# A change to a kernel

A Trainium2 kernel in raw Bass. Each change is traced through the code before it is run; then its result is given, and at the end why.

## The inputs

From the reference program:

~~~python
kernel_name = 'mk_pixart_resid_d2_seqx_r8_bb6ec2'
~~~

The reference program's inputs, by name, type and shape:

~~~text
x: float32 [32, 64, 128]
cond_1024: float32 [32, 128]
ctx_1024: float32 [32, 64, 128]
L0_xcond_W_attn: float32 [64, 256]
L0_xcond_b_attn: float32 [64]
L0_xcond_W_comb: float32 [128, 256]
L0_xcond_b_comb: float32 [128]
L0_xcond_W_ih: float32 [128, 128]
L0_xcond_b_ih: float32 [128]
L0_xcond_W_hh: float32 [128, 128]
L0_xcond_b_hh: float32 [128]
L0_xcond_W_out: float32 [128, 128]
L0_xcond_b_out: float32 [128]
L0_ffn_router_w: float32 [64, 128]
L0_ffn_e_bias: float32 [64]
L0_ffn_Wg: float32 [64, 128, 64]
L0_ffn_Wu: float32 [64, 128, 64]
L0_ffn_Wd: float32 [64, 64, 128]
L0_ffn_SWg: float32 [128, 128]
L0_ffn_SWu: float32 [128, 128]
L0_ffn_SWd: float32 [128, 128]
L1_xcond_attn1_wq: float32 [128, 1024]
L1_xcond_attn1_wk: float32 [128, 1024]
L1_xcond_attn1_wv: float32 [128, 1024]
L1_xcond_attn1_wo: float32 [1024, 128]
L1_xcond_attn1_bo: float32 [128]
L1_xcond_attn2_wq: float32 [128, 1024]
L1_xcond_attn2_wk: float32 [128, 1024]
L1_xcond_attn2_wv: float32 [128, 1024]
L1_xcond_attn2_wo: float32 [1024, 128]
L1_xcond_attn2_bo: float32 [128]
L1_xcond_ff_w1: float32 [128, 1024]
L1_xcond_ff_b1: float32 [1024]
L1_xcond_ff_w2: float32 [512, 128]
L1_xcond_ff_b2: float32 [128]
L1_xcond_norm1_w: float32 [128, 256]
L1_xcond_norm1_b: float32 [256]
L1_xcond_norm2_w: float32 [128, 256]
L1_xcond_norm2_b: float32 [256]
L1_xcond_norm3_w: float32 [128, 256]
L1_xcond_norm3_b: float32 [256]
L1_ffn_weight: float32 [128, 128]
L1_ffn_disha: float32 [64, 128]
~~~

## The kernel

This version passes the check below. Parts that the changes do not touch are left out, as marked.

~~~python
from contextlib import ExitStack
import concourse.bass as bass
from concourse import mybir
F32 = mybir.dt.float32
F16 = mybir.dt.float16
ALU = mybir.AluOpType
ACT = mybir.ActivationFunctionType
# ... lines 8 to 13 stand in the diff
class Tally:
    def __init__(self, engine, sem, per):
        self.engine, self.sem, self.per = engine, sem, per
        self.base, self.n = 0, 0
    def round(self, k):
        assert self.n in (0, self.per), (self.n, self.per)
        self.base, self.n = k * self.per, 0
    def end(self):
        assert self.n == self.per, (self.n, self.per)
    def mark(self, ins):
        ins.then_inc(self.sem, 1)
        self.n += 1
    def settle(self, ins):
        self.mark(ins)
        self.engine.wait_ge(self.sem, self.base + self.n)
def build(nc, ins, out):
    B, T, D = ins["x"].shape
    L = ins["ctx_1024"].shape[1]
    E, _, I = ins["L0_ffn_Wg"].shape
    TL = P // B
    NT = T // TL
    CH = 4
    TPC = NT // CH
    SPC = T // CH
    CT = SPC * B
    PAIRS = E // 2
    NPAIR = B // 2
    G = 8
    GE = E // G
    TOPG = 4
    DH = 64
    H = ins["L1_xcond_attn1_wq"].shape[1] // DH
# ... lines 46 to 49 left out
    with ctx:
        def sb(name, shape, dt=F32):
            return ctx.enter_context(nc.sbuf_tensor(name, shape, dt))
        def sem(name):
            return ctx.enter_context(nc.semaphore(name))
        ident = sb("ident", [P, P])
        ident16 = sb("ident16", [P, P], F16)
        ones_row = sb("ones_row", [1, P])
        ebmask = sb("ebmask", [P, B])
        blockmask = sb("blockmask", [P, CT])
        tri = sb("tri", [P, G, G])
        upto = sb("upto", [P, P])
        same = sb("same", [P, P])
        consts = sb("consts", [P, 4])
        k_split, k_rsqrt, k_half, k_eps = (consts[:, i:i + 1] for i in range(4))
# ... lines 65 to 70 left out
        bout_row = sb("bout_row", [1, P])
        bcomb = sb("bcomb", [P, 1])
        b2col = sb("b2col", [P, 2])
        bh = sb("bh", [P, 1])
        ebias = sb("ebias", [P, E])
        dd = sb("dd", [P, P])
        w_eff = sb("w_eff", [P, P])
        w_attnT = sb("w_attnT", [P, 2, 2 * L])
        w_T = sb("w_T", [P, 4, P])
# ... lines 80 to 86 stand in the diff
        swg = sb("swg", [P, P])
        swu = sb("swu", [P, P])
        swd = sb("swd", [P, P])
        M = [sb(f"M{a}", [P, 2, H, P], F16) for a in range(2)]
# ... lines 91 to 101 left out
        cen = sb("cen", [P, NT, P])
        xnT = sb("xnT", [P, NT * P])
        xT = sb("xT", [P, B, T])
        wv32 = xT[:, :, :].rearrange("p (a b) t -> p a (b t)", a=2)
        Hc = sb("Hc", [P, SPC, B])
# ... lines 107 to 112 left out
        e_sb = sb("e_sb", [B, 2 * L])
        nmax = sb("nmax", [B, 1])
# ... lines 115 to 129 stand in the diff
        stats = sb("stats", [P, TPC, 6])
        mv = sb("mv", [P, TPC, 2])
        rstd = sb("rstd", [P, TPC])
        ez = sb("ez", [P, TPC, E])
        score = sb("score", [P, TPC, E])
        lanes, lanes2 = (t[:, :, :].rearrange("p n (a l) -> p (n a) l", l=16) for t in (ez, score))
        sfc = sb("sfc", [P, TPC, E])
        gtop = sb("gtop", [P, TPC, G, 8])
        gsum = sb("gsum", [P, TPC, G])
        gcmp = sb("gcmp", [P, 2, TPC, G * G])
# ... lines 140 to 146 left out
        coefT = sb("coefT", [P, CT], F16)
        thcb = sb("thcb", [P, 2, 2, CT])
        th, cbs = thcb[:, 0], thcb[:, 1]
        ctx_tok = thcb[:, :, :, :].rearrange("p a b (n d) -> p (a b n) d", d=P)
        ga = ex[:, 2, :]
        gu = ex[:, 3:5, :]
        hid = ex[:, 5:7, :]
# ... lines 154 to 157 left out
        def stream(x, gv, pp, po):
# ... lines 159 to 169 left out
            for name, n in (("st", 6), ("mv", 2), ("rstd", 1)):
                t[name] = sb(f"{x}_{name}_sb", [P, n])
            for name in ("amax", "asum"):
# ... lines 173 to 189 stand in the diff
            *(f"{x}_{y}" for x in "AB" for y in (
                "slices", "ctx_split", "x2_ps", "stats", "rstd", "norm", "nT_ps", "h32", "h_hi", "h_lo", "G_ps", "G_hi", "G_lo",
# ... lines 192 to 194 left out
        def apart(eng):
# ... lines 196 to 201 stand in the diff
        groups.append(("rnn_w_in", [(0, tr(raw_attn[:, 0:D])), (L, tr(raw_attn[:, 0:D])),
                                    (2 * L, tr(raw_attn[:, D:])), (3 * L, tr(raw_attn[:, D:]))],
# ... lines 204 to 208 left out
        for g in range(4):
            groups.append(("ctx_in", [(i * P, tr(ctx_tok[:, 4 * g + i, :])) for i in range(4)],
                           ctxT[:, g * 512:(g + 1) * 512], None))
# ... lines 212 to 218 stand in the diff
        N_RNN = len(groups)
# ... lines 220 to 224 left out
        for a in range(2):
            for g in range(4):
                heads = range(8 * (g // 2) + g % 2, 8 * (g // 2) + 8, 2)
# ... lines 228 to 265 stand in the diff
                for a in range(2):
# ... lines 267 to 274 left out
        def _(sp):
            xv = ins["x"].rearrange("b (n t) d -> t b n d", t=TL)
            for tl in range(TL):
                sp.dma_start(xtok[tl * B:(tl + 1) * B, :, :], xv[tl]).then_inc(s["x_in"], 16)
# ... lines 279 to 281 left out
            for a in range(2):
                for j, w in enumerate(("wq", "wk")):
                    sp.dma_start(raw_qk[:, 2 * a + j, :], ins[f"L1_xcond_attn{a + 1}_{w}"]).then_inc(s["qk_in"], 16)
            for a in range(2):
                sp.dma_start(wv32[:, a, :], ins[f"L1_xcond_attn{a + 1}_wv"]).then_inc(s["wv_in"], 16)
# ... lines 287 to 294 stand in the diff
                             ins["L0_ffn_Wd"].rearrange("(n a) i h -> a i n h", a=2)[a]).then_inc(s["moe_w_in"], 16)
            for a in range(2):
# ... lines 297 to 301 left out
                sp.dma_start(bo_row[a][:, :], ins[f"L1_xcond_attn{a + 1}_bo"].unsqueeze(0)).then_inc(s["att_w_in"], 16)
            sp.dma_start(w1[:, :], ins["L1_xcond_ff_w1"]).then_inc(s["att_w_in"], 16)
# ... lines 304 to 317 left out
        def _(pool):
            chain = [0]
            def settle(ins_):
                chain[0] += 1
                ins_.then_inc(s["pool_chain"], 1)
                pool.wait_ge(s["pool_chain"], chain[0])
# ... lines 324 to 328 left out
            settle(nc.gpsimd.affine_select(out=tri[:, :, :], in_=tri[:, :, :], compare_op=ALU.is_gt, fill=0.0, base=0,
# ... lines 330 to 336 stand in the diff
                for t2 in range(TL):
                    settle(nc.gpsimd.tensor_copy(same[r, t2 * B:(t2 + 1) * B], ident[r, r]))
# ... lines 339 to 378 left out
            pool.wait_ge(s["setup_ps"], N_RNN)
# ... lines 380 to 386 left out
            pool.wait_ge(s["wv_in"], 32)
# ... lines 388 to 412 stand in the diff
            pool.wait_ge(s["vbd_zero"], 2)
# ... lines 414 to 426 left out
                    tally.settle(nc.gpsimd.tensor_tensor(t["rstd"][:, :], t["mv"][:, 1:2], k_eps, ALU.add))
                    nc.gpsimd.tensor_tensor(t["rstd"][:, :], t["rstd"][:, :], k_rsqrt, ALU.pow)\
# ... lines 429 to 445 left out
        def _(act):
# ... lines 447 to 465 left out
            copy = nc.scalar.copy
# ... lines 467 to 471 left out
            def rnn_exp(t):
                act.wait_ge(s["nmax_ready"], t + 1)
                nc.scalar.activation(e_sb[:, :], bank(6)[0:B, 0:2 * L], ACT.Exp, bias=nmax[:, :],
# ... lines 475 to 533 stand in the diff
            def half(first, last):
                if first is not None:
# ... lines 536 to 538 left out
                    if a == 0:
                        nc.scalar.copy(t["x2s"][:, :], xT_f[:, bass.ts(pair, P)]).then_inc(s[f"{x}_slices"], 1)
                        nc.scalar.copy(t["ctx32"][:, :], ctxT[:, bass.ts(pair, P)])
                        nc.scalar.copy(t["c"][:, 0, :], ctxT[:, bass.ts(pair, P)]).then_inc(s[f"{x}_slices"], 1)
# ... lines 543 to 580 left out
        def _(dve):
            V = nc.vector
            chain = [0]
            def settle(ins_):
                chain[0] += 1
                ins_.then_inc(s["dve_setup"], 1)
                dve.wait_ge(s["dve_setup"], chain[0])
# ... lines 588 to 646 left out
            settle(V.tensor_tensor(bh[:, :], b2col[:, 0:1], b2col[:, 1:2], add))
            dve.wait_ge(s["norm_in"], 16 * 8)
# ... lines 649 to 656 stand in the diff
                    V.tensor_reduce(nmax[:, :], bank(6)[0:B, 0:L], AX_X, ALU.max, negate=True)\
                     .then_inc(s["nmax_ready"], 1)
                elif place == 1:
                    dve.wait_ge(s["exp_ready"], t + 1)
                    rt.settle(V.reciprocal(rsum[:, :], esum[:, :]))
# ... lines 662 to 695 stand in the diff
                    dve.wait_ge(s["pro_dve"], pt.base + pt.n)
                    apart(dve)
                    for t in range(TPC):
                        last = V.bn_aggr(mv[:, t, :], stats[:, t, :])
# ... lines 700 to 739 stand in the diff
                    dve.wait_ge(s["pro_dve"], pt.base + pt.n)
                    apart(dve)
# ... lines 742 to 793 stand in the diff
                settle(last)
# ... lines 795 to 900 left out
        def _(pe):
            mm = nc.tensor.matmul
            need = {"rnn_w_in": 16 * 15, "ctx_in": 32, "xn_ready": 1, "qk_in": 64,
                    "norm_in": 16 * 8}
            def setup(g):
                what, items, dst, after = groups[g]
# ... lines 907 to 914 stand in the diff
                    if item[0] == "t":
# ... lines 916 to 921 left out
# ... lines 922 to 994 stand in the diff
                mm(bank(2 + n % 2), b, xn2T[:, :], start=True, stop=True).then_inc(s["gu_ps"], 1)
                if n < PAIRS:
# ... lines 997 to 1032 stand in the diff
                    t, q = streams[x], 2 * i + a
                    small = bank(t["small"])
                    if a == 0:
# ... lines 1036 to 1038 left out
                        nc.tensor.transpose(small[:, 128:256], t["x2s"][:, :], ident[:, :]).then_inc(s[f"{x}_x2_ps"], 1)
                    pe.wait_ge(s[f"{x}_norm"], q + 1)
                    nc.tensor.transpose(small[:, 0:128], t["nrm"][:, :], ident[:, :]).then_inc(s[f"{x}_nT_ps"], 1)
                    src = t["h"] if a == 0 else t["c"]
# ... lines 1043 to 1045 left out
                    if last is not None:
                        _, i2, a2 = last
# ... lines 1048 to 1142 left out
~~~

## The check

Each version is built for the chip and then run in the instruction-level simulator with its race detector on. The run must end, and the outputs must be finite and agree with the reference within bounds. A version can fail by a data race, a semaphore race, a deadlock, NaN or inf, wrong values, a read of memory that it has not written, or a refusal by the build. The simulator fills memory that was never written with NaN and refuses most reads of bytes that still belong to an earlier tile.

## Change 1, to the kernel above

~~~diff
--- before.py
+++ after.py
@@ -8,6 +8,7 @@
 AX_X = mybir.AxisListType.X
 P = 128
 EPS = 1e-5
+HALVES = ((0, 0), (1, 0), (0, 1))
 SPLIT = 4097.0
 TAKEN = -3.0e38
 IDLE_GAPS = 4
@@ -80,7 +81,7 @@
         w_T2 = sb("w_T2", [P, 2 * P + B + E])
         w_outT, condT, w_routerT = w_T2[:, 0:P], w_T2[:, 2 * P:2 * P + B], w_T2[:, 2 * P + B:]
         ctxT = sb("ctxT", [P, B * L])
-        encC = sb("encC", [P, NPAIR, P])
+        encC = sb("encC", [P, 2, NPAIR, P], F16)
         wg = sb("wg", [P, E, I])
         wu = sb("wu", [P, E, I])
         wd = sb("wd", [P, PAIRS, P])
@@ -115,15 +116,15 @@
         esum = sb("esum", [B, 1])
         rsum = sb("rsum", [B, 1])
         diag = sb("diag", [B, B])
-        eb = sb("eb", [P, B])
+        eb = sb("eb", [P, 2, B], F16)
         comb = sb("comb", [P, B])
-        flags = sb("flags", [P, TPC])
-        incl = sb("incl", [P, TPC])
-        excl = sb("excl", [P, TPC])
-        carry = sb("carry", [P, 1])
+        flags = sb("flags", [P, NT])
+        incl = sb("incl", [P, NT])
+        excl = sb("excl", [P, NT])
         blocks = sb("blocks", [P, CT])
+        xn2_next = blocks
         bsum = sb("bsum", [P, 2, TPC])
-        keep = sb("keep", [P, TPC])
+        keep = sb("keep", [P, NT])
         x1c = ex[:, 0, :].rearrange("p (n d) -> p n d", d=P)
         xn2c = sb("xn2c", [P, TPC, P])
         xn2T = ex[:, 1, :]
@@ -173,17 +174,17 @@
                 t[name] = sb(f"{x}_{name}_sb", [P, 2, HP])
             t["small"] = 0 if x == "A" else 1
             return t
-        enc_f = encC[:, :, :].rearrange("p j d -> p (j d)")
+        enc_f = encC[:, :, :, :].rearrange("p x j d -> p (x j d)").bitcast(F32)
         streams = {"A": stream("A", wg_f, wd_f[:, 0:2048], wd_f[:, 2048:4096]),
                    "B": stream("B", wu_f, xnT, enc_f)}
         ps = ctx.enter_context(nc.psum_tensor("ps", [P, 8, 512], F32))
         s = {n: sem(n) for n in (
             "consts_ready", "waited_apart", "pick_ready", "x_in", "rnn_w_in", "ctx_in", "moe_w_in", "att_w_in", "qk_in", "norm_in", "out_stored",
             "setup_ps", "setup_dve", "setup_act", "split_hi", "dve_setup", "den0_ready", "den_ready", "xn_ready", "pool_chain", "exact_ready",
-            "xnc_ready", "logits_ready", "nmax_ready", "exp_ready", "diag_ready", "eT_ready", "eb_ready",
+            "xnc_ready", "logits_ready", "nmax_ready", "exp_ready", "diag_ready", "eT_ready", "eb_hi", "eb_lo",
             "comb_ps_ready", "comb_ready", "hn_ready", "h_ready", "rnn_dve",
             "wout_ps", "flags_ready", "cnt_ready", "stats_ready", "rstd_ready", "norm_ready", "tr_ready",
-            "x1T_ready", "xn2T_ready", "router_ps", "ez_ready", "coef_ready", "coefT_ps", "coefT_ready",
+            "x1T_ready", "xn2_next_ready", "xn2T_ready", "router_ps", "ez_ready", "coef_ready", "coefT_ps", "coefT_ready",
             "pro_dve", "gu_ps", "cb_ps", "th_ready", "cb_ready", "gu_ready", "hid_ready", "y_ready", "x2_ready",
             "unit_dve",
             "vbd_zero", "wv_in", "wv_split",
@@ -196,6 +197,7 @@
             eng.sem_inc(s["waited_apart"], 1)
         def bank(i):
             return ps[:, i, :]
+        COMB, ET, HN = (slice(2 * L + i * B, 2 * L + (i + 1) * B) for i in range(3))
         groups = []
         def tr(in_):
             return ("t", in_)
@@ -212,7 +214,7 @@
         for g in range(4):
             groups.append(("none", [(i * P, ("m", ctxT[:, (4 * g + i) * P:(4 * g + i + 1) * P], w_T[:, 1, :]))
                                     for i in range(4)],
-                           encC[:, 4 * g:4 * g + 4, :].rearrange("p a b -> p (a b)"), 3 + g))
+                           tuple(encC[:, x, 4 * g:4 * g + 4, :] for x in range(2)), 3 + g))
         for g in range(4):
             groups.append(("xn_ready", [(i * P, tr(xn[:, 4 * g + i, :])) for i in range(4)],
                            xnT[:, g * 512:(g + 1) * 512], None))
@@ -228,38 +230,61 @@
                 groups.append(("none", [((h % 8 // 2) * P, ("m", big[64 * (h % 2):64 * (h % 2) + 64, 2 * a, h // 2, :],
                                                        big[64 * (h % 2):64 * (h % 2) + 64, 2 * a + 1, h // 2, :]))
                                         for h in heads],
-                               (M[a], heads[0]), N_RNN + 8 - 1))
+                               tuple(M[a][:, x, heads[0]:heads[0] + 7:2, :] for x in range(2)), N_RNN + 8 - 1))
         n_norm = len(groups)
         groups.append(("norm_in", [(j * B, ("m", norm_w[:, j // 2, (j % 2) * P:(j % 2 + 1) * P], condT))
                                    for j in range(6)], ss[:, :, :].rearrange("p a b -> p (a b)"), 2))
         N_SETUP = len(groups)
+        def splits(g):
+            return isinstance(groups[g][2], tuple)
+        setup_sem = ["setup_dve" if g % 2 == 0 or splits(g) else "setup_act" for g in range(N_SETUP)]
+        setup_count = [setup_sem[:g + 1].count(setup_sem[g]) for g in range(N_SETUP)]
+        split_count = [sum(splits(i) for i in range(g + 1)) for g in range(N_SETUP)]
         def evacuated(eng, g):
-            eng.wait_ge(s["setup_act"] if g % 2 else s["setup_dve"], g // 2 + 1)
+            eng.wait_ge(s[setup_sem[g]], setup_count[g])
+        def all_evacuated(eng, g):
+            for name in ("setup_dve", "setup_act"):
+                if name in setup_sem[:g + 1]:
+                    eng.wait_ge(s[name], setup_sem[:g + 1].count(name))
         def width(items):
             last, what = items[-1]
             n = what[1].shape[0] if what[0] == "t" else what[2].shape[-1]
             return last + n
-        def splits(g):
-            return isinstance(groups[g][2], tuple)
         def evac_split(dve, g):
-            m, h0 = groups[g][2]
-            hi, lo = (m[:, x, h0:h0 + 7:2, :] for x in range(2))
+            hi, lo = groups[g][2]
             src = bank(g % 8).rearrange("p (a b) -> p a b", b=P)
             dve.wait_ge(s["setup_ps"], g + 1)
             nc.vector.tensor_copy(hi, src).then_inc(s["split_hi"], 1)
-            dve.wait_ge(s["split_hi"], g - N_RNN - 7)
-            nc.vector.tensor_tensor(lo, src, hi, ALU.subtract)\
-              .then_inc(s["setup_act"] if g % 2 else s["setup_dve"], 1)
+            dve.wait_ge(s["split_hi"], split_count[g])
+            nc.vector.tensor_tensor(lo, src, hi, ALU.subtract).then_inc(s[setup_sem[g]], 1)
         def evac(eng, copy, g):
-            need, items, dst, _ = groups[g]
+            dst = groups[g][2]
             eng.wait_ge(s["setup_ps"], g + 1)
-            copy(dst, bank(g % 8)[:, 0:width(items)]).then_inc(s["setup_act"] if g % 2 else s["setup_dve"], 1)
+            copy(dst, bank(g % 8)[:, 0:width(groups[g][1])]).then_inc(s[setup_sem[g]], 1)
         GAPS = IDLE_GAPS * SPC
-        PRO = {0: 0, 1: 1, 3: 2, 5: 3, 7: 4, 9: 5, 12: 6}
+        STOPS = {40: 0, 44: 1, 48: 2, 52: 3, 56: "sum", 57: "count", 58: "keep"}
+        PRO = {0: "project", 2: "residual", 3: "stats", 5: "norm", 6: "x1T", 8: "xn2T", 10: "router",
+               **{12 + i: ("route", i) for i in range(12)}, 25: "coefT"}
         UNITS = PAIRS + 1
-        U0, U1 = 13, 60
-        unit_gap = [U0 + (n * (U1 - U0)) // (UNITS - 1) for n in range(UNITS)]
-        units_at = {g: [n for n in range(UNITS) if unit_gap[n] == g] for g in range(GAPS + 4)}
+        U0 = 26
+        unit_gap = [U0 + 2 * min(n, PAIRS - 1) for n in range(UNITS)]
+        END_GAP = unit_gap[-1] + 5
+        def units_at(gap, m, tail, delay=0):
+            return [(chunk, n) for chunk, g in ((tail, gap + GAPS), (m, gap)) if chunk is not None
+                    for n in range(UNITS) if unit_gap[n] + delay == g]
+        def others(m, n):
+            if isinstance(m, int) and m == 0 and n < 2:
+                return None
+            return m * UNITS + n - (1 if n else 0)
+        def stages(eng, stage):
+            stage(0, None, None, True)
+            stage(1, 0, None, True)
+            with eng.Fori(0, CH - 2) as j:
+                stage(j + 2, j + 1, j, True)
+            stage(CH, CH - 1, CH - 2, False)
+            stage(CH + 1, None, CH - 1, False)
+        def gaps_of(m, tail):
+            return range(GAPS if m is not None or tail is None else END_GAP - GAPS + 1)
         ROUNDS = NPAIR // 2
         def turns(eng, half):
             def body(i, before):
@@ -287,8 +312,7 @@
             sp.dma_start(wg[:, :, :], ins["L0_ffn_Wg"].rearrange("e h i -> h e i")).then_inc(s["moe_w_in"], 16)
             for sbuf, name in ((swg, "L0_ffn_SWg"), (swu, "L0_ffn_SWu"), (swd, "L0_ffn_SWd")):
                 sp.dma_start(sbuf[:, :], ins[name]).then_inc(s["moe_w_in"], 16)
-            evacuated(sp, N_SETUP - 1)
-            evacuated(sp, N_SETUP - 2)
+            all_evacuated(sp, N_SETUP - 1)
             sp.dma_start(wu[:, :, :], ins["L0_ffn_Wu"].rearrange("e h i -> h e i")).then_inc(s["moe_w_in"], 16)
             for a in range(2):
                 sp.dma_start(wd[a * I:(a + 1) * I, :, :],
@@ -330,7 +354,7 @@
                                            pattern=[[1, G], [-1, G]], channel_multiplier=0))
             for i, v in enumerate((SPLIT, -0.5, 0.5, EPS)):
                 settle(nc.gpsimd.memset(consts[:, i:i + 1], v))
-            settle(nc.gpsimd.memset(carry[:, :], 0.0))
+            settle(nc.gpsimd.memset(eb[:, :, :], 0.0))
             settle(nc.gpsimd.memset(same[:, :], 0.0))
             for tl in range(TL):
                 r = slice(tl * B, (tl + 1) * B)
@@ -388,25 +412,27 @@
             settle(nc.gpsimd.tensor_copy(wv[:, :, 0, :], wv32))
             nc.gpsimd.tensor_tensor(wv[:, :, 1, :], wv32, wv[:, :, 0, :], ALU.subtract).then_inc(s["wv_split"], 1)
             pool.wait_ge(s["wv_split"], 1)
-            def stage(m):
-                t = Tally(pool, s["rstd_ready"], 2)
-                t.round(m)
-                pool.wait_ge(s["stats_ready"], m + 1)
-                t.settle(nc.gpsimd.tensor_tensor(rstd[:, :], mv[:, :, 1], k_eps.broadcast_to([P, TPC]), ALU.add))
-                t.mark(nc.gpsimd.tensor_tensor(rstd[:, :], rstd[:, :], k_rsqrt.broadcast_to([P, TPC]), ALU.pow))
-                for n in range(UNITS):
-                    done = m * UNITS + n
-                    pool.wait_ge(s["gu_ready"], done + 1)
-                    if n < PAIRS:
-                        pool.wait_ge(s["cb_ready"], m * PAIRS + n + 1)
-                    if n >= 2:
-                        pool.wait_ge(s["y_ready"], done - 1)
-                    other = cbs[:, n % 2, :] if n < PAIRS else k_half.broadcast_to([P, CT])
-                    nc.gpsimd.tensor_tensor(hid[:, n % 2, :], gu[:, n % 2, :], other, ALU.mult)\
-                      .then_inc(s["hid_ready"], 1)
-            stage(0)
-            with pool.Fori(0, CH - 1) as m:
-                stage(m + 1)
+            def unit(m, n):
+                done = m * UNITS + n
+                pool.wait_ge(s["gu_ready"], done + 1)
+                if n < PAIRS:
+                    pool.wait_ge(s["cb_ready"], m * PAIRS + n + 1)
+                if others(m, n) is not None:
+                    pool.wait_ge(s["y_ready"], others(m, n))
+                other = cbs[:, n % 2, :] if n < PAIRS else k_half.broadcast_to([P, CT])
+                nc.gpsimd.tensor_tensor(hid[:, n % 2, :], gu[:, n % 2, :], other, ALU.mult)\
+                  .then_inc(s["hid_ready"], 1)
+            def stage(k, m, tail, recur):
+                for gap in gaps_of(m, tail):
+                    if m is not None and PRO.get(gap) == "stats":
+                        t = Tally(pool, s["rstd_ready"], 2)
+                        t.round(m)
+                        pool.wait_ge(s["stats_ready"], m + 1)
+                        t.settle(nc.gpsimd.tensor_tensor(rstd[:, :], mv[:, :, 1], k_eps.broadcast_to([P, TPC]), ALU.add))
+                        t.mark(nc.gpsimd.tensor_tensor(rstd[:, :], rstd[:, :], k_rsqrt.broadcast_to([P, TPC]), ALU.pow))
+                    for chunk, n in units_at(gap, m, tail, 1):
+                        unit(chunk, n)
+            stages(pool, stage)
             pool.wait_ge(s["y_ready"], CH * UNITS)
             for x in "AB":
                 nc.gpsimd.memset(streams[x]["V"], 0.0).then_inc(s["vbd_zero"], 1)
@@ -475,59 +501,56 @@
                                      accum_out=esum[:, :]).then_inc(s["exp_ready"], 1)
             def rnn_tanh(t, st):
                 act.wait_ge(s["hn_ready"], t + 1)
-                nc.scalar.activation(Hc[:, st, :], bank(7)[:, 64:64 + B], ACT.Tanh, bias=bh[:, :])\
+                nc.scalar.activation(Hc[:, st, :], bank(6)[:, HN], ACT.Tanh, bias=bh[:, :])\
                   .then_inc(s["h_ready"], 1)
             def xn_chunk(k):
-                if not isinstance(k, int):
+                if not (isinstance(k, int) and k == 0):
                     act.wait_ge(s["hn_ready"], k * SPC)
                 nc.scalar.copy(xnc[:, :], xnT[:, bass.ds(k * CT, CT)]).then_inc(s["xnc_ready"], 1)
             def part(m, p):
-                if p == 3:
+                if p == "x1T":
                     act.wait_ge(s["tr_ready"], 2 * m + 1)
                     act.wait_ge(s["wv_split"], 1)
                     nc.scalar.copy(xT[:, :, bass.ds(m * SPC, SPC)].rearrange("p b t -> p t b"),
-                                   bank(1).rearrange("p (t b) -> p t b", b=B)).then_inc(s["x1T_ready"], 1)
-                elif p == 4:
+                                   bank(7).rearrange("p (t b) -> p t b", b=B)).then_inc(s["x1T_ready"], 1)
+                elif p == "router":
                     act.wait_ge(s["router_ps"], m + 1)
-                    nc.scalar.activation(ez[:, :, :], bank(0)[:, 0:TPC * E].rearrange("p (n e) -> p n e", e=E),
+                    nc.scalar.activation(ez[:, :, :], bank(7)[:, 0:TPC * E].rearrange("p (n e) -> p n e", e=E),
                                          ACT.Exp, scale=-1.0).then_inc(s["ez_ready"], 1)
-                elif p == 6:
+            def unit(m, n):
+                if n == 0:
                     act.wait_ge(s["coefT_ps"], m + 1)
-                    nc.scalar.copy(coefT[:, :], bank(4)[:, 0:256].bitcast(F16)).then_inc(s["coefT_ready"], 1)
-            def unit(m, n):
+                    if not (isinstance(m, int) and m == 0):
+                        act.wait_ge(s["cb_ps"], m * PAIRS)
+                    nc.scalar.copy(coefT[:, :], bank(7)[:, 0:256].bitcast(F16)).then_inc(s["coefT_ready"], 1)
                 done = m * UNITS + n
                 act.wait_ge(s["gu_ps"], done + 1)
-                if n >= 2:
-                    act.wait_ge(s["gu_ready"], done - 1)
+                if others(m, n) is not None:
+                    act.wait_ge(s["gu_ready"], others(m, n))
                 nc.scalar.activation(th[:, n % 2, :], bank(n % 2), ACT.Tanh, scale=0.5).then_inc(s["th_ready"], 1)
                 if n < PAIRS:
                     act.wait_ge(s["cb_ps"], m * PAIRS + n + 1)
-                    if n >= 2:
-                        act.wait_ge(s["hid_ready"], done - 1)
+                    if others(m, n) is not None:
+                        act.wait_ge(s["hid_ready"], others(m, n))
                     nc.scalar.copy(cbs[:, n % 2, :], bank(4)).then_inc(s["cb_ready"], 1)
-            def stage(k, m, recur):
+            def stage(k, m, tail, recur):
                 if recur:
                     xn_chunk(k)
-                for gap in range(GAPS):
+                for gap in gaps_of(m, tail):
                     st, place = divmod(gap, IDLE_GAPS)
                     if recur:
                         if place == 0:
                             rnn_exp(k * SPC + st)
                         elif place == 3:
                             rnn_tanh(k * SPC + st, st)
-                    if m is not None:
-                        if gap in PRO:
-                            part(m, PRO[gap])
-                        for n in units_at[gap]:
-                            unit(m, n)
+                    if m is not None and gap in PRO:
+                        part(m, PRO[gap])
+                    for chunk, n in units_at(gap, m, tail):
+                        unit(chunk, n)
             evacuated(act, 2)
             nc.scalar.copy(Hc[:, SPC - 1, :], condT).then_inc(s["h_ready"], 1)
-            evacuated(act, N_RNN - 1)
-            evacuated(act, N_RNN - 2)
-            stage(0, None, True)
-            with act.Fori(0, CH - 1) as m:
-                stage(m + 1, m, True)
-            stage(CH, CH - 1, False)
+            all_evacuated(act, N_RNN - 1)
+            stages(act, stage)
             act.wait_ge(s["x2_ready"], CH)
             act.wait_ge(s["vbd_zero"], 2)
             xT_f = xT[:, :, :].rearrange("p b t -> p (b t)")
@@ -649,8 +672,7 @@
             evacuated(dve, 2)
             settle(V.tensor_tensor(w_eff[:, :], w_T2[:, P:2 * P], dd[:, :], add))
             rt = Tally(dve, s["rnn_dve"], SPC)
-            pt = Tally(dve, s["pro_dve"], 84)
-            ut = Tally(dve, s["unit_dve"], UNITS)
+            pt = Tally(dve, s["pro_dve"], 76)
             def rnn(t, place):
                 if place == 0:
                     dve.wait_ge(s["logits_ready"], t + 1)
@@ -662,34 +684,42 @@
                     V.tensor_scalar(diag[:, :], ident[0:B, 0:B], rsum[:, :], 2.0, mul, mul)\
                      .then_inc(s["diag_ready"], 1)
                     dve.wait_ge(s["eT_ready"], t + 1)
-                    V.tensor_tensor(eb[:, :], bank(7)[:, 0:B], ebmask[:, :], mul).then_inc(s["eb_ready"], 1)
+                    V.tensor_tensor(eb[:, 0, :], bank(6)[:, ET], ebmask[:, :], mul).then_inc(s["eb_hi"], 1)
+                    dve.wait_ge(s["eb_hi"], t + 1)
+                    for a in range(2):
+                        r = slice(a * L, (a + 1) * L)
+                        V.tensor_tensor(eb[r, 1, a::2], bank(6)[r, ET][:, a::2], eb[r, 0, a::2], sub)\
+                         .then_inc(s["eb_lo"], 1)
                 elif place == 2:
                     dve.wait_ge(s["comb_ps_ready"], t + 1)
-                    V.tensor_scalar(comb[:, :], bank(6)[:, 128:128 + B], bcomb[:, :], 0.0, add, ALU.max)\
+                    V.tensor_scalar(comb[:, :], bank(6)[:, COMB], bcomb[:, :], 0.0, add, ALU.max)\
                      .then_inc(s["comb_ready"], 1)
+            def stops(p):
+                if isinstance(p, int):
+                    dve.wait_ge(s["exact_ready"], (p + 1) * 17)
+                    settle(V.tensor_tensor_scan(blocks[:, :], blockmask[:, :],
+                                                cen[:, :, :].rearrange("p n d -> p (n d)")[:, p * CT:(p + 1) * CT],
+                                                0.0, mul, add))
+                    b4 = blocks[:, :].rearrange("p (n k x) -> p n k x", k=4, x=32)[:, :, :, 31]
+                    settle(V.tensor_tensor(bsum[:, 0, :], b4[:, :, 0], b4[:, :, 1], add))
+                    settle(V.tensor_tensor(bsum[:, 1, :], bsum[:, 0, :], b4[:, :, 2], add))
+                    settle(V.tensor_tensor(bsum[:, 0, :], bsum[:, 1, :], b4[:, :, 3], add))
+                    settle(V.tensor_scalar(flags[:, p * TPC:(p + 1) * TPC], bsum[:, 0, :], 0.0, None, ALU.is_equal))
+                elif p == "sum":
+                    settle(V.tensor_tensor_scan(incl[:, :], blockmask[:, 1:1 + NT], flags[:, :], 0.0, mul, add))
+                    V.tensor_tensor(excl[:, :], incl[:, :], flags[:, :], sub).then_inc(s["flags_ready"], 1)
+                elif p == "keep":
+                    dve.wait_ge(s["cnt_ready"], 1)
+                    settle(V.tensor_scalar(keep[:, :], bank(7)[:, 0:NT], 0.0, None, ALU.is_equal))
             def part(m, p):
-                if p == 0:
-                    dve.wait_ge(s["exact_ready"], (m + 1) * 17)
-                    pt.settle(V.tensor_tensor_scan(blocks[:, :], blockmask[:, :],
-                                                   cen[:, :, :].rearrange("p n d -> p (n d)")[:, bass.ds(m * CT, CT)],
-                                                   0.0, mul, add))
-                    b4 = blocks[:, :].rearrange("p (n k x) -> p n k x", k=4, x=32)[:, :, :, 31]
-                    pt.settle(V.tensor_tensor(bsum[:, 0, :], b4[:, :, 0], b4[:, :, 1], add))
-                    pt.settle(V.tensor_tensor(bsum[:, 1, :], bsum[:, 0, :], b4[:, :, 2], add))
-                    pt.settle(V.tensor_tensor(bsum[:, 0, :], bsum[:, 1, :], b4[:, :, 3], add))
-                    pt.settle(V.tensor_scalar(flags[:, :], bsum[:, 0, :], 0.0, None, ALU.is_equal))
-                    pt.settle(V.tensor_tensor_scan(incl[:, :], blockmask[:, 1:1 + TPC], flags[:, :], carry[:, :], mul, add))
-                    pt.settle(V.tensor_copy(carry[:, :], incl[:, TPC - 1:TPC]))
-                    V.tensor_tensor(excl[:, :], incl[:, :], flags[:, :], sub).then_inc(s["flags_ready"], 1)
-                elif p == 2:
-                    dve.wait_ge(s["cnt_ready"], m + 1)
-                    pt.settle(V.tensor_scalar(keep[:, :], bank(2)[:, 0:TPC], 0.0, None, ALU.is_equal))
+                if p == "residual":
                     dve.wait_ge(s["wout_ps"], m + 1)
                     dve.wait_ge(s["exact_ready"], CH * 17)
                     for t in range(TPC):
-                        pt.mark(V.scalar_tensor_tensor(x1c[:, t, :], bank(0)[:, t * P:(t + 1) * P], keep[:, t:t + 1],
+                        pt.mark(V.scalar_tensor_tensor(x1c[:, t, :], bank(7)[:, t * P:(t + 1) * P], keep[:, bass.ds(m * TPC + t, 1)],
                                                        xtok[:, bass.ds(m * TPC + t, 1), :].rearrange("p n d -> p (n d)"),
                                                        mul, add))
+                elif p == "stats":
                     dve.wait_ge(s["pro_dve"], pt.base + pt.n)
                     for t in range(TPC):
                         pt.mark(V.bn_stats(stats[:, t, :], x1c[:, t, :]))
@@ -700,40 +730,51 @@
                         if t < TPC - 1:
                             pt.mark(last)
                     last.then_inc(s["stats_ready"], 1)
+                elif p == "norm":
                     dve.wait_ge(s["rstd_ready"], 2 * (m + 1))
                     for t in range(TPC):
                         V.tensor_scalar(xn2c[:, t, :], x1c[:, t, :], mv[:, t, 0:1], rstd[:, t:t + 1], sub, mul)\
                          .then_inc(s["norm_ready"], 1)
-                elif p == 3:
+                elif p == "xn2T":
                     dve.wait_ge(s["tr_ready"], 2 * m + 2)
-                    V.tensor_copy(xn2T[:, :], bank(3)).then_inc(s["xn2T_ready"], 1)
-                elif p == 5:
+                    V.tensor_copy(xn2_next[:, :], bank(7)).then_inc(s["xn2_next_ready"], 1)
+                elif isinstance(p, tuple):
+                    route(m, p[1])
+            def route(m, i):
+                ga_, gb_ = (gcmp[:, x, :, :].rearrange("p n (a b) -> p n a b", a=G) for x in range(2))
+                if i == 0:
                     dve.wait_ge(s["ez_ready"], m + 1)
                     pt.settle(V.tensor_scalar(ez[:, :, :], ez[:, :, :], 1.0, None, add))
                     pt.settle(V.reciprocal(score[:, :, :], ez[:, :, :]))
-                    pt.settle(V.tensor_tensor(sfc[:, :, :], score[:, :, :],
-                                              ebias[:, :].unsqueeze(1).broadcast_to([P, TPC, E]), add))
-                    apart(dve)
-                    for t in range(TPC):
-                        for g in range(G):
-                            pt.mark(V.max(gtop[:, t, g, :], sfc[:, t, g * GE:(g + 1) * GE]))
-                    dve.wait_ge(s["pro_dve"], pt.base + pt.n)
-                    pt.settle(V.tensor_tensor(gsum[:, :, :], gtop[:, :, :, 0], gtop[:, :, :, 1], add))
-                    ga_, gb_ = (gcmp[:, i, :, :].rearrange("p n (a b) -> p n a b", a=G) for i in range(2))
-                    for t in range(TPC):
+                elif i in (1, 2, 3, 4):
+                    t = i - 1
+                    if t == 0:
+                        pt.settle(V.tensor_tensor(sfc[:, :, :], score[:, :, :],
+                                                  ebias[:, :].unsqueeze(1).broadcast_to([P, TPC, E]), add))
+                        apart(dve)
+                    for g in range(G):
+                        pt.mark(V.max(gtop[:, t, g, :], sfc[:, t, g * GE:(g + 1) * GE]))
+                elif i in (5, 6):
+                    if i == 5:
+                        dve.wait_ge(s["pro_dve"], pt.base + pt.n)
+                        pt.settle(V.tensor_tensor(gsum[:, :, :], gtop[:, :, :, 0], gtop[:, :, :, 1], add))
+                    for t in range(2 * (i - 5), 2 * (i - 5) + 2):
                         me = gsum[:, t, :].unsqueeze(2).broadcast_to([P, G, G])
                         it = gsum[:, t, :].unsqueeze(1).broadcast_to([P, G, G])
                         pt.mark(V.tensor_tensor(ga_[:, t], it, me, ALU.is_gt))
                         pt.mark(V.tensor_tensor(gb_[:, t], it, me, ALU.is_equal))
+                elif i == 7:
                     dve.wait_ge(s["pro_dve"], pt.base + pt.n)
                     pt.settle(V.tensor_tensor(gb_, gb_, tri[:, :, :].unsqueeze(1).broadcast_to([P, TPC, G, G]), mul))
                     pt.settle(V.tensor_tensor(gcmp[:, 0, :, :], gcmp[:, 0, :, :], gcmp[:, 1, :, :], add))
+                elif i == 8:
                     pt.settle(V.tensor_reduce(grank[:, :, :], ga_, AX_X, add))
                     pt.settle(V.tensor_scalar(grank[:, :, :], grank[:, :, :], float(TOPG), None, ALU.is_lt))
                     m4 = masked[:, :, :].rearrange("p n (g e) -> p n g e", g=G)
                     pt.settle(V.tensor_tensor(m4, sfc[:, :, :].rearrange("p n (g e) -> p n g e", g=G),
                                               grank[:, :, :].unsqueeze(3).broadcast_to([P, TPC, G, GE]), mul))
                     pt.settle(V.tensor_scalar(masked[:, :, :], masked[:, :, :], 0.0, None, add))
+                elif i == 9:
                     apart(dve)
                     for t in range(TPC):
                         pt.mark(V.max(top8[:, t, :], masked[:, t, :]))
@@ -742,52 +783,60 @@
                     for t in range(TPC):
                         pt.mark(V.match_replace(left[:, t, :], top8[:, t, :], masked[:, t, :], TAKEN))
                     dve.wait_ge(s["pro_dve"], pt.base + pt.n)
+                elif i == 10:
                     pt.settle(V.scalar_tensor_tensor(coef[:, :, :].rearrange("p n e -> p (n e)"),
                                                      left[:, :, :].rearrange("p n e -> p (n e)"), TAKEN / 2,
                                                      score[:, :, :].rearrange("p n e -> p (n e)"), ALU.is_lt, mul))
                     pt.settle(V.tensor_reduce(csum[:, :], coef[:, :, :], AX_X, add))
                     pt.settle(V.tensor_scalar(csum[:, :], csum[:, :], 1e-20, None, add))
                     pt.settle(V.reciprocal(csum[:, :], csum[:, :]))
+                else:
                     pt.settle(V.tensor_scalar(csum[:, :], csum[:, :], 2.5 * 0.5, None, mul))
                     pt.settle(V.tensor_tensor(coef[:, :, :], coef[:, :, :],
                                               csum[:, :].unsqueeze(2).broadcast_to([P, TPC, E]), mul))
                     pt.settle(V.tensor_copy(coef2[:, :, 0, :], coef[:, :, :]))
                     V.tensor_tensor(coef2[:, :, 1, :], coef[:, :, :], coef2[:, :, 0, :], sub).then_inc(s["coef_ready"], 1)
+            def start_units(m):
+                if not (isinstance(m, int) and m == 0):
+                    dve.wait_ge(s["gu_ps"], m * UNITS)
+                V.tensor_copy(xn2T[:, :], xn2_next[:, :]).then_inc(s["xn2T_ready"], 1)
             def unit(m, n):
                 done = m * UNITS + n
                 dve.wait_ge(s["th_ready"], done + 1)
-                if n > 0:
+                if others(m, n) is not None or n == 1:
                     dve.wait_ge(s["gu_ready"], done)
-                ut.settle(V.scalar_tensor_tensor(ga[:, :], th[:, n % 2, :], 1.0, bank(n % 2), add, mul))
-                if n >= 2:
-                    dve.wait_ge(s["hid_ready"], done - 1)
+                V.scalar_tensor_tensor(ga[:, :], th[:, n % 2, :], 1.0, bank(n % 2), add, mul)\
+                 .then_inc(s["unit_dve"], 1)
+                dve.wait_ge(s["unit_dve"], done + 1)
+                if others(m, n) is not None:
+                    dve.wait_ge(s["hid_ready"], others(m, n))
                 V.tensor_tensor(gu[:, n % 2, :], ga[:, :], bank(2 + n % 2), mul).then_inc(s["gu_ready"], 1)
-            def stage(k, m, recur):
+            def add_units(m):
+                dve.wait_ge(s["y_ready"], (m + 1) * UNITS)
+                dst = xT[:, :, bass.ds(m * SPC, SPC)].rearrange("p b t -> p t b")
+                dve.wait_ge(s["x1T_ready"], m + 1)
+                V.tensor_tensor(dst, dst, bank(5).rearrange("p (t b) -> p t b", b=B), add)\
+                 .then_inc(s["x2_ready"], 1)
+            def stage(k, m, tail, recur):
                 if recur:
                     rt.round(k)
                 if m is not None:
                     pt.round(m)
-                    ut.round(m)
-                for gap in range(GAPS + 1):
+                for gap in gaps_of(m, tail):
                     st, place = divmod(gap, IDLE_GAPS)
-                    if recur and gap < GAPS:
+                    if recur:
                         rnn(k * SPC + st, place)
-                    if m is not None:
-                        if gap in PRO:
-                            part(m, PRO[gap])
-                        for n in units_at.get(gap - 1, []):
-                            unit(m, n)
-                if m is not None:
-                    dve.wait_ge(s["gu_ready"], (m + 1) * UNITS)
-                    dve.wait_ge(s["y_ready"], (m + 1) * UNITS)
-                    dst = xT[:, :, bass.ds(m * SPC, SPC)].rearrange("p b t -> p t b")
-                    dve.wait_ge(s["x1T_ready"], m + 1)
-                    V.tensor_tensor(dst, dst, bank(5).rearrange("p (t b) -> p t b", b=B), add)\
-                     .then_inc(s["x2_ready"], 1)
-            stage(0, None, True)
-            with dve.Fori(0, CH - 1) as m:
-                stage(m + 1, m, True)
-            stage(CH, CH - 1, False)
+                    if isinstance(k, int) and k == 0 and gap in STOPS:
+                        stops(STOPS[gap])
+                    if m is not None and gap in PRO:
+                        part(m, PRO[gap])
+                    if m is not None and gap == U0:
+                        start_units(m)
+                    for chunk, n in units_at(gap, m, tail, 1):
+                        unit(chunk, n)
+                    if tail is not None and gap + GAPS == END_GAP:
+                        add_units(tail)
+            stages(dve, stage)
             evacuated(dve, n_norm)
             for j in range(6):
                 last = V.tensor_scalar(ss[:, j, :], ss[:, j, :], norm_b[:, j:j + 1], 1.0 if j % 2 == 0 else 0.0, add, add)
@@ -907,8 +956,7 @@
                 if what != "none":
                     pe.wait_ge(s[what], need[what])
                 if after is not None:
-                    evacuated(pe, after)
-                    evacuated(pe, after - 1)
+                    all_evacuated(pe, after)
                 if g >= 8:
                     evacuated(pe, g - 8)
                 for n, (col, item) in enumerate(items):
@@ -922,73 +970,71 @@
             pe.wait_ge(s["consts_ready"], 2)
             for g in range(N_SETUP):
                 setup(g)
-            evacuated(pe, N_SETUP - 1)
-            evacuated(pe, N_SETUP - 2)
-            def rnn(t, st, place):
+            all_evacuated(pe, N_SETUP - 1)
+            def rnn(chunk, st, place):
+                t = chunk * SPC + st
                 h_prev = Hc[:, (st - 1) % SPC, :]
                 xs = xnc[:, st * B:(st + 1) * B]
-                logits, comb_ps = bank(6)[0:B, 0:2 * L], bank(6)[:, 128:128 + B]
-                eT, hn = bank(7)[:, 0:B], bank(7)[:, 64:64 + B]
+                logits, comb_ps, eT, hn = bank(6)[0:B, 0:2 * L], bank(6)[:, COMB], bank(6)[:, ET], bank(6)[:, HN]
                 if place == 0:
                     if st == 0:
-                        pe.wait_ge(s["xnc_ready"], (t + 1) if isinstance(t, int) else kk[0] + 1)
+                        pe.wait_ge(s["xnc_ready"], chunk + 1)
+                    pe.wait_ge(s["h_ready"], t + 1)
                     mm(logits, xs, w_attnT[:, 0, :], start=True, stop=False)
                     mm(logits, ones_row[0:1, 0:B], battn_row[:, :], start=False, stop=False)
-                    pe.wait_ge(s["h_ready"], t + 1)
                     mm(logits, h_prev, w_attnT[:, 1, :], start=False, stop=True).then_inc(s["logits_ready"], 1)
                 elif place == 1:
                     pe.wait_ge(s["diag_ready"], t + 1)
                     mm(eT, e_sb[:, :], diag[:, :], start=True, stop=True).then_inc(s["eT_ready"], 1)
                 elif place == 2:
+                    pe.wait_ge(s["eb_lo"], 2 * t + 2)
                     mm(comb_ps, w_T[:, 0, :], xs, start=True, stop=False)
-                    pe.wait_ge(s["eb_ready"], t + 1)
-                    for j in range(NPAIR):
-                        last = mm(comb_ps[:, 2 * j:2 * j + 2], encC[:, j, :], eb[:, 2 * j:2 * j + 2],
-                                  start=False, stop=(j == NPAIR - 1))
+                    for u, v in HALVES:
+                        for j in range(NPAIR):
+                            last = mm(comb_ps[:, 2 * j:2 * j + 2], encC[:, u, j, :], eb[:, v, 2 * j:2 * j + 2],
+                                      start=False, stop=(v == 1 and j == NPAIR - 1))
                     last.then_inc(s["comb_ps_ready"], 1)
                 else:
+                    pe.wait_ge(s["comb_ready"], t + 1)
                     mm(hn, w_T[:, 3, :], h_prev, start=True, stop=False)
-                    pe.wait_ge(s["comb_ready"], t + 1)
                     mm(hn, w_T[:, 2, :], comb[:, :], start=False, stop=True).then_inc(s["hn_ready"], 1)
-            kk = [0]
             def part(m, p):
-                if p == 0:
+                if p == "project":
                     pe.wait_ge(s["h_ready"], (m + 1) * SPC + 1)
+                    if not (isinstance(m, int) and m == 0):
+                        pe.wait_ge(s["coefT_ready"], m)
                     for t in range(TPC):
                         hs = Hc[:, t * TL:(t + 1) * TL, :].rearrange("p t b -> p (t b)")
-                        mm(bank(0)[:, t * P:(t + 1) * P], hs, w_outT, start=True, stop=False)
-                        last = mm(bank(0)[:, t * P:(t + 1) * P], ones_row[:, :], bout_row[:, :], start=False, stop=True)
+                        mm(bank(7)[:, t * P:(t + 1) * P], hs, w_outT, start=True, stop=False)
+                        last = mm(bank(7)[:, t * P:(t + 1) * P], ones_row[:, :], bout_row[:, :], start=False, stop=True)
                     last.then_inc(s["wout_ps"], 1)
-                elif p == 1:
-                    pe.wait_ge(s["flags_ready"], m + 1)
-                    mm(bank(2)[:, 0:TPC], upto[:, :], flags[:, :], start=True, stop=False)
-                    mm(bank(2)[:, 0:TPC], same[:, :], excl[:, :], start=False, stop=True).then_inc(s["cnt_ready"], 1)
-                elif p == 3:
-                    pe.wait_ge(s["norm_ready"], (m + 1) * TPC)
-                    for src, bk in ((x1c, 1), (xn2c, 3)):
-                        for t in range(TPC):
-                            last = nc.tensor.transpose(bank(bk)[:, t * P:(t + 1) * P], src[:, t, :], ident[:, :])
-                        last.then_inc(s["tr_ready"], 1)
-                elif p == 4:
-                    pe.wait_ge(s["xn2T_ready"], m + 1)
-                    for t in range(TPC):
-                        last = mm(bank(0)[:, t * E:(t + 1) * E], xn2T[:, t * P:(t + 1) * P], w_routerT,
+                elif p in ("x1T", "xn2T"):
+                    if p == "x1T":
+                        pe.wait_ge(s["norm_ready"], (m + 1) * TPC)
+                    else:
+                        pe.wait_ge(s["x1T_ready"], m + 1)
+                    for t in range(TPC):
+                        last = nc.tensor.transpose(bank(7)[:, t * P:(t + 1) * P],
+                                                   (x1c if p == "x1T" else xn2c)[:, t, :], ident[:, :])
+                    last.then_inc(s["tr_ready"], 1)
+                elif p == "router":
+                    pe.wait_ge(s["xn2_next_ready"], m + 1)
+                    for t in range(TPC):
+                        last = mm(bank(7)[:, t * E:(t + 1) * E], xn2_next[:, t * P:(t + 1) * P], w_routerT,
                                   start=True, stop=True)
                     last.then_inc(s["router_ps"], 1)
-                elif p == 6:
+                elif p == "coefT":
                     pe.wait_ge(s["coef_ready"], m + 1)
                     for t in range(TPC):
-                        last = nc.tensor.transpose(bank(4)[:, 0:256].bitcast(F16)[:, t * P:(t + 1) * P],
+                        last = nc.tensor.transpose(bank(7)[:, 0:256].bitcast(F16)[:, t * P:(t + 1) * P],
                                                    coef2[:, t, :, :].rearrange("p a e -> p (a e)"), ident16[:, :])
                     last.then_inc(s["coefT_ps"], 1)
             def unit(m, n):
-                done = m * UNITS + n
                 if n == 0:
-                    pe.wait_ge(s["ez_ready"], m + 1)
-                    pe.wait_ge(s["x1T_ready"], m + 1)
+                    pe.wait_ge(s["xn2T_ready"], m + 1)
                     pe.wait_ge(s["moe_w_in"], 16 * MOE_DMAS)
-                if n >= 2:
-                    pe.wait_ge(s["gu_ready"], done - 1)
+                if others(m, n) is not None:
+                    pe.wait_ge(s["gu_ready"], others(m, n))
                 a, b = (wg[:, 2 * n:2 * n + 2, :].rearrange("p e i -> p (e i)"),
                         wu[:, 2 * n:2 * n + 2, :].rearrange("p e i -> p (e i)")) if n < PAIRS else (swg[:, :], swu[:, :])
                 mm(bank(n % 2), a, xn2T[:, :], start=True, stop=True)
@@ -997,36 +1043,34 @@
                     if n == 0:
                         pe.wait_ge(s["coefT_ready"], m + 1)
                         pe.wait_ge(s["pick_ready"], 2)
-                    else:
+                    if not (isinstance(m, int) and m == 0 and n == 0):
                         pe.wait_ge(s["cb_ready"], m * PAIRS + n)
                     mm(bank(4), pick[:, n, :], coefT[:, :],
                        start=True, stop=True).then_inc(s["cb_ps"], 1)
             def down(m, n):
+                if n == 0 and not (isinstance(m, int) and m == 0):
+                    pe.wait_ge(s["x2_ready"], m)
                 pe.wait_ge(s["hid_ready"], m * UNITS + n + 1)
                 mm(bank(5), wd[:, n, :] if n < PAIRS else swd[:, :], hid[:, n % 2, :],
                    start=(n == 0), stop=(n == UNITS - 1)).then_inc(s["y_ready"], 1)
-            def stage(k, m, recur):
-                kk[0] = k
-                for gap in range(GAPS + 2):
+            def stage(k, m, tail, recur):
+                for gap in gaps_of(m, tail):
                     st, place = divmod(gap, IDLE_GAPS)
-                    if recur and gap < GAPS:
-                        rnn(k * SPC + st, st, place)
-                    if m is not None:
-                        if gap in PRO:
-                            part(m, PRO[gap])
-                        for n in units_at.get(gap - 2, []):
-                            down(m, n)
-                        for n in units_at[gap]:
-                            unit(m, n)
-                if m is not None:
-                    pe.wait_ge(s["x2_ready"], m + 1)
-            stage(0, None, True)
-            with pe.Fori(0, CH - 1) as m:
-                stage(m + 1, m, True)
-            stage(CH, CH - 1, False)
+                    if recur:
+                        rnn(k, st, place)
+                    if isinstance(k, int) and k == 0 and STOPS.get(gap) == "count":
+                        pe.wait_ge(s["flags_ready"], 1)
+                        mm(bank(7)[:, 0:NT], upto[:, :], flags[:, :], start=True, stop=False)
+                        mm(bank(7)[:, 0:NT], same[:, :], excl[:, :], start=False, stop=True).then_inc(s["cnt_ready"], 1)
+                    if m is not None and gap in PRO:
+                        part(m, PRO[gap])
+                    for chunk, n in units_at(gap, m, tail, 3):
+                        down(chunk, n)
+                    for chunk, n in units_at(gap, m, tail):
+                        unit(chunk, n)
+            stages(pe, stage)
             pe.wait_ge(s["att_w_in"], 16 * ATT_DMAS)
             pe.wait_ge(s["wv_split"], 1)
-            HALVES = ((0, 0), (0, 1), (1, 0))
             def half(first, last):
                 if first is not None:
                     x, i, a = first
~~~

### Trace

1. Hunks in order.
 - `HALVES` moves to module level as `((0,0),(1,0),(0,1))`.
 - `encC` becomes F16 `[P,2,NPAIR,P]`, `eb` F16 `[P,2,B]`. `flags`, `incl`, `excl`, `keep` widen to `NT`; `carry` goes; `xn2_next = blocks`.
 - `enc_f` is bitcast; semaphores `eb_hi`, `eb_lo`, `xn2_next_ready` are new.
 - Slices `COMB`, `ET`, `HN` all lie in bank 6.
 - The setup groups for `encC` become splits; `setup_sem`, `setup_count`, `split_count`, `all_evacuated` are new.
 - New schedule: `STOPS`, `PRO`, `unit_gap`, `units_at`, `others`, `stages`, `gaps_of`; units spill into the next stage as `tail`.
 - SP waits change; Pool memsets `eb` and takes the new stages; ACT, DVE and PE are rewritten to suit. Prologue PSUM work moves to bank 7.

2. Sizes. Four groups of four cover `NPAIR`, so NPAIR=16, B=32, TL=4. Four `xn` groups give NT=16, T=64, TPC=4, SPC=16, CT=512. `w_T` and the pair layout give L=64; `coefT` transposes give E=64, PAIRS=32, UNITS=33. GAPS=64; `unit_gap` runs 26, 28, ... 88, 88; END_GAP=93; the tail-only stage runs gaps 0..29. Down has delay 3, so the last is 91, tail gap 27; `add_units` is at tail gap 29. Every delayed unit falls inside the range.

3. `encC` bytes: 2*16*128*2 = 8192, as 16*128*4 before, and `enc_f` is again 2048 F32 columns. `eb` stays 128 bytes. The other growth is about 190 bytes; no total can be formed.

4. Setup counting. The `3 + g` fields put ctx groups at 3..6, enc at 7..10, xn at 11..14, so N_RNN=15; M groups are 23..30 and norm is 31. Through group 14, `setup_dve` counts evens (8) plus splits 7 and 9 = 10, and `setup_act` counts 1,3,5,11,13 = 5. `split_count` is 1..4 for enc and 5..12 for M, matching one `split_hi` increment each. Each semaphore now has one engine if the unprinted evacuation loops choose by `splits(g)` in group order. Those loops are left out and take no edit; M splits at both parities already needed such a choice. Unresolved, small risk.

5. Do bank 6 groups clear each other? The Trainium skill's PSUM page says a first matmul clears the written-bits of the whole bank in its quadrants, so interleaved groups would lose sums. Each place now waits before its first matmul: `h_ready` t+1, `diag_ready`, `eb_lo` 2t+2, `comb_ready`. The groups then run whole, and work between uses other banks. No group is left open.

6. Bank 6 collisions for one t. ACT exp and DVE `nmax` read logits; eT waits `diag_ready`, which follows `exp_ready`. Both `eb_lo` increments follow DVE's eT reads, and comb waits for both. The hn matmuls follow `comb_ready`; the next logits follow ACT's tanh through `h_ready`. Every write is behind the previous read.

7. Who writes the zeros of `eb[:,1]`? `memset(eb)` on Pool takes the settled place of the `carry` memset; PE waits `consts_ready` 2, whose increments are not printed. The low half is written only for rows `a*64..` and columns `a::2`, after `eb_hi` t+1. DVE rewrites `eb` at t+1 only after waiting `comb_ps_ready` t+1. The F16 products hi*hi, lo*hi, hi*lo leave errors near 2^-22 for ordinary magnitudes. The low half assumes the mask is one there; its construction is left out, while the factor 2.0 sits in `diag`.

8. Stops in stage 0. Per chunk: one scan, three sums, one flag write, all settled. `blockmask[:,1:17]` lies inside one 32-column block, whose only break would be at its start, so one scan replaces the carried ones. `cnt` at gap 57 writes bank 7, `keep` reads it at gap 58 and settles. Can `project(0)` overwrite it early? It waits `h_ready` 17, which needs tanh 15, hence comb 15, which DVE issues at gap 62 after that settle. Ordered.

9. Tally 76: residual 4, stats 4, aggr 3, route 2+33+9+2+4+8+4+3 = 65. Sum 76; the old 84 had seven stop settles and one keep. The assertion holds.

10. Bank 7 in one chunk. Project waits `coefT_ready` m for m>0; residual reads it on DVE; x1T transposes wait `norm_ready`, which is later on DVE and behind a `pro_dve` wait. xn2T waits `x1T_ready`; router waits `xn2_next_ready`; coefT waits `coef_ready`, behind `ez_ready`. Each overwrite follows its reader.

11. `xn2_next` to `xn2T` is a same-engine read after write with no direct wait in `start_units`. The Trainium skill says the DVE drain does not make that safe. But DVE has waited `ez_ready` m+1 in route 0; ACT's ez waits `router_ps`, and PE's router waited `xn2_next_ready` m+1. That closes the order transitively. `xn2T` itself is overwritten only after `gu_ps` m*33. The next `xn2_next` write follows `tr_ready`, which PE raises after consuming `xn2T_ready`.

12. Slots across chunks. With 33 units, unit (m,0) shares slot 0 with unit 32 of the previous chunk. `others(m,0)` = 33m; `others(m,1)` = 33m covers unit 31; `others(m,n)` = 33m+n-1 covers unit n-2. Only chunk 0, n<2 waits for none. `ga` waits `gu_ready` done, and (0,1) is kept by `or n == 1`. `coefT` waits `cb_ps` 32m; bank 4 waits `cb_ready` 32m+n.

13. Deadlock at the seam, gaps 24 to 29.
 - PE at 24 issues units 31 and 32; unit 32 needs gu 31 of DVE gap 23.
 - PE at 25 answers eT, takes coefT (coef from DVE gap 23), then down 30, which needs Pool unit 30.
 - DVE at 25 does units 31, 32, needing hid 30 and 31. Pool unit 32 needs y 31, down 30.
 - DVE at 26 copies `xn2T` after gu_ps 33m. PE issues gate/up of (m,0) before waiting `coefT_ready`, and ACT copies coefT before its `gu_ps` wait.
 - PE at 27 does downs 31, 32. DVE at 29 does unit (m,1), fed at PE gap 28, then `add_units`, satisfied by gap 27. PE down (m,0) at 29 waits `x2_ready` m, after its own eT for that gap.
 No cycle appears. First trip, chunk 0, has no tail; the last stage ends with `add_units(3)` at gap 29.

14. Early prologue against tail. Pool at gap 3 takes rstd before tail unit 20; DVE takes stats before its unit 20, which needs hid of unit 18 from gap 63. PE unit 20 needs gu of unit 18. No circular wait. Symbolic `m=j+1` spans 1..2 and `k=j+2` spans 2..3, so slices stay in bounds.

15. `keep[:, bass.ds(m*TPC+t, 1)]` is a pointer scalar at a run-time offset. The Trainium skill allows a [P,1] operand read per partition, but does not say whether a register may address it. A refusal is possible, not shown.

16. Splitting routes: `V.max` for t=1..3 follows rnn or unit instructions, not a bare wait; `apart` remains after each settle that precedes a max. `gsum` waits for all marks at gap 17.

17. PE's old closing `x2_ready` wait is gone. ACT waits `x2_ready` 4 before the stream slices; the PE wait on slices stands in left-out lines. The stream use of reordered `HALVES` is also left out.

18. Weighing. No fault is established. The riskiest new access is `xn2_next` into `xn2T`, closed by `ez_ready` m+1 behind `router_ps`. Remaining doubts are the dynamic scalar, the unprinted evacuation loops and the reordered halves. The forecast is a pass.

Verdict before the run: it passes the check (chance of passing: 75 in 100).

### Result

The version passed the check.

## Why change 1 passed

A near version deadlocked:

~~~text
DeadlockException: Deadlock detected!
simulate(): machine quiescent with 19 timeline(s) still parked — deadlock:
  core 0 I-10567: parked on SemWait { wait: SyncWait { sync_type: semaphore, id: 234, ant_name: Some("f_out"), wait_mode: sem_ge_reg, wait_value: None, wait_reg: Some("SP_tmp_92") }, receive_overhead_ns: 0 }
  core 0 I-1175: parked on SemWait { wait: SyncWait { sync_type: semaphore, id: 123, ant_name: Some("nmax_ready"), wait_mode: sem_ge_imm, wait_value: Some(17), wait_reg: None }, receive_overhead_ns: 8 }
[cut]
~~~

From that version to this one:

~~~diff
--- before.py
+++ after.py
@@ -505,5 +505,5 @@
                   .then_inc(s["h_ready"], 1)
             def xn_chunk(k):
-                if not isinstance(k, int):
+                if not (isinstance(k, int) and k == 0):
                     act.wait_ge(s["hn_ready"], k * SPC)
                 nc.scalar.copy(xnc[:, :], xnT[:, bass.ds(k * CT, CT)]).then_inc(s["xnc_ready"], 1)
@@ -972,5 +972,6 @@
                 setup(g)
             all_evacuated(pe, N_SETUP - 1)
-            def rnn(t, st, place):
+            def rnn(chunk, st, place):
+                t = chunk * SPC + st
                 h_prev = Hc[:, (st - 1) % SPC, :]
                 xs = xnc[:, st * B:(st + 1) * B]
@@ -978,5 +979,5 @@
                 if place == 0:
                     if st == 0:
-                        pe.wait_ge(s["xnc_ready"], (t + 1) if isinstance(t, int) else kk[0] + 1)
+                        pe.wait_ge(s["xnc_ready"], chunk + 1)
                     pe.wait_ge(s["h_ready"], t + 1)
                     mm(logits, xs, w_attnT[:, 0, :], start=True, stop=False)
@@ -998,5 +999,4 @@
                     mm(hn, w_T[:, 3, :], h_prev, start=True, stop=False)
                     mm(hn, w_T[:, 2, :], comb[:, :], start=False, stop=True).then_inc(s["hn_ready"], 1)
-            kk = [0]
             def part(m, p):
                 if p == "project":
@@ -1055,9 +1055,8 @@
                    start=(n == 0), stop=(n == UNITS - 1)).then_inc(s["y_ready"], 1)
             def stage(k, m, tail, recur):
-                kk[0] = k
                 for gap in gaps_of(m, tail):
                     st, place = divmod(gap, IDLE_GAPS)
                     if recur:
-                        rnn(k * SPC + st, st, place)
+                        rnn(k, st, place)
                     if isinstance(k, int) and k == 0 and STOPS.get(gap) == "count":
                         pe.wait_ge(s["flags_ready"], 1)
~~~

The place most easily broken is the peeled `stage(1, 0, None, True)`. The recurrent part now runs with the plain integer k=1; in the earlier kernel the only integer k with recurrence was 0.

`xn_chunk` raises `xnc_ready` once per chunk, for k=0..3, so it never exceeds 4. PE now waits `chunk + 1`, which is 2 at k=1.

In the near version an integer t took `t + 1`. At k=1, t=16, so PE asked for 17. The printed wait on `nmax_ready` 17 is ACT's `rnn_exp(16)`. DVE must supply it after `logits_ready` 17, which PE never raises. The PE wait itself is in the cut part, so that link is likely, though the arithmetic fixes it; the `f_out` wait is likely downstream. In the earlier kernel t=0 made `t + 1` right by coincidence.

The guard `k == 0` in `xn_chunk` is a separate edit. The near version skipped `hn_ready` 16 at k=1, but ACT had already waited for that count in `rnn_tanh(15, 15)`, just before, and PE's reads of chunk 0 precede the increment. The skipped wait therefore opened no race on `xnc` and played no part in the deadlock.

The deciding rule comes from the code: a wait must count the increments actually made, one per chunk.

On a chip. No chip run of this version is shown, and a pass in the simulator leaves that open.

The trace in hindsight. The forecast was right, but no step examined `xnc_ready`, or the `hn_ready` wait ahead of the `xnc` copy. Step 13's "No cycle appears" covered only the seam. The count of chunks, 1 then 2, was the nearest way to a deadlock.

Step 16 is false: "`V.max` for t=1..3 follows rnn or unit instructions". For t=2, at gap 15, DVE has no rnn work at place 3 and gap 14 holds no unit, so it follows the t=1 `V.max` directly.

The tally of 76 and the unit and gap counts recount correctly. The pass settles in the simulator step 15's register-addressed scalar and the doubts resting on left-out lines: step 4's evacuation loops, step 7's mask, step 17's stream use. Step 8's claim about `blockmask` breaks was a guess.

To carry over. When a loop's first trips are peeled, recheck each test of `isinstance(..., int)` at the new integer trips: compute the awaited value there and compare it with the increments made per chunk.
